# A change to a kernel

A Trainium2 kernel in raw Bass. Each change is traced through the code before it is run; then its result is given, and at the end why.

## The inputs

The reference program's inputs, by name, type and shape:

~~~text
x: float32 [625, 768]
src: int32 [10000]
dst: int32 [10000]
edge_type_34: int32 [10000]
edge_type_8: int32 [10000]
L0_gnn_W1: float32 [8, 768, 768]
L0_gnn_root1: float32 [768, 768]
L0_gnn_b1: float32 [768]
L0_gnn_W2: float32 [8, 768, 768]
L0_gnn_root2: float32 [768, 768]
L0_gnn_b2: float32 [768]
L1_gnn_W_rel: float32 [34, 768, 768]
L1_gnn_W_root: float32 [768, 768]
L1_gnn_b_rgcn: float32 [768]
L1_gnn_W_gcn: float32 [768, 768]
L1_gnn_b_gcn: float32 [768]
L2_gnn_W1: float32 [768, 768]
L2_gnn_a_src1: float32 [8, 96]
L2_gnn_a_dst1: float32 [8, 96]
L2_gnn_b1: float32 [768]
L2_gnn_W2: float32 [768, 768]
L2_gnn_a_src2: float32 [1, 768]
L2_gnn_a_dst2: float32 [1, 768]
L2_gnn_b2: float32 [768]
L3_gnn_W: float32 [64, 64]
L3_gnn_attn_l: float32 [1, 12, 64]
L3_gnn_attn_r: float32 [1, 12, 64]
L3_gnn_W_res: float32 [64, 64]
~~~

## The kernel

This version passes the check below. Parts that the changes do not touch are left out, as marked.

~~~python
from contextlib import ExitStack
import concourse.bass as bass
from concourse import mybir
ALU = mybir.AluOpType
ACT = mybir.ActivationFunctionType
AX = mybir.AxisListType
F32 = mybir.dt.float32
F32R = mybir.dt.float32r
F16 = mybir.dt.float16
I32 = mybir.dt.int32
P = 128
N, D, E = 625, 768, 10000
NG = -(-N // P)
NP = NG * P
LAST = N - (NG - 1) * P
KT = D // P
HALF = D // 2
EP, EC = 125, 80
NT = 84
R0, R1 = 8, 34
# ... lines 21 to 23 left out
TC = 2
TO = NG - TC
NVB = 8
NV = -(-(E // 171) // NVB) * NVB
GB = 6
RB = 8
MB = 4
GU = 2 * GB
CW = NP // 2
EPS = 1e-5
ds = bass.ds
def gnn_kernel(nc, a, out):
    ctx = ExitStack()
    with ctx:
        def sb(name, shape, dt=F32):
            return ctx.enter_context(nc.sbuf_tensor(name, shape, dt))
        def sem(name):
            return ctx.enter_context(nc.semaphore(name))
# ... lines 42 to 45 left out
        w_hi = sb("w_hi", [P, 2, KT, HALF], F32R)
        w_lo = sb("w_lo", [P, 2, KT, HALF], F32R)
        R = sb("R", [P, NG, 780])
# ... lines 49 to 52 left out
        raw = arena[:, 0:4608].rearrange("p (b k n) -> p b k n", b=2, k=KT)
        ust = arena[:, 4608:6528].rearrange("p (g n) -> p g n", g=NG)
        gat = arena[:, 6528:6528 + GB * D].rearrange("p (b n) -> p b n", b=GB)
# ... lines 56 to 66 left out
        onehot = sb("onehot", [P, MB, P])
# ... lines 68 to 80 left out
        oh_r = gat.rearrange("p b n -> p (b n)").bitcast(F16)[:, 0:NT * (R0 + R1)].rearrange("p (t n) -> p t n", t=NT)
        ctw = counts[0:R1, 1].rearrange("p g n -> p (g n)")
        has, rank, key, urow = (ctw[:, NP * i:NP * (i + 1)] for i in range(4))
        ov_f = ctw[0:1, NP * 4:NP * 4 + 4 * TO * R1].rearrange("p (a b) -> p a b", a=4)
        ov_cmp = gat[0:1].rearrange("p b n -> p (b n)").bitcast(F16)[:, 0:NV * TO * R1].rearrange("p (a b) -> p a b", a=NV)
        src_rows = h[:, 0:2 * TC, :]
        hc = [[t[:].rearrange("p k n -> p (k n)")[:, KT * TC * P * i:KT * TC * P * (i + 1)].rearrange("p (k n) -> p k n", k=KT)
# ... lines 88 to 96 stand in the diff
            for d in shape[1:]:
                n *= d
            t = R[:].rearrange("p g n -> p (g n)")[0:shape[0], at[0]:at[0] + n]
            at[0] += n
# ... lines 101 to 139 left out
        keyT = sb("keyT", [P, NG, R1])
        lidx = sb("lidx", [P, TC * R1], I32)
        vidx = sb("vidx", [P, 1], I32)
        urow_g = sb("urow_g", [P, GU])
        ubase = sb("ubase", [P, 2])
        nid = sb("nid", [P, NG], F16)
        ov = sb("ov", [1, 2, NV + 1], I32)
        kinv = sb("kinv", [P, NG, 64])
        ident = sb("ident", [P, P])
        iota = sb("iota", [P, P + 2])
        iota16 = sb("iota16", [P, NP + 1], F16)
# ... lines 151 to 168 left out
        ps = ctx.enter_context(nc.psum_tensor("ps", [P, 8, 512], F32))
# ... lines 170 to 173 left out
        h_d = nc.dram_tensor("h_d", [NP, D], F32, kind="Internal").ap()
        kinv_d = nc.dram_tensor("kinv_d", [NP, R0 + R1], F32, kind="Internal").ap()
        rows_d = nc.dram_tensor("rows_d", [3, 2 * H3, NP], F32, kind="Internal").ap()
        S = {n: sem(n) for n in (
            "x_in edges_in dve_nop w64_in consts vec_ok ln_var ln_std ln_h hT_tp hT_hi hT_lo "
            "w_hi w_lo steps evac pool_idx pool_nop msg_oh agg_pe acc_out "
            "srt_rs srt_ps srt_rhs srt_mm srt_tab cnt_oh cnt_pe k_inv kinv_st w_pr w_done "
            "key_ok key_tp ov_ok urow_st urow_ok u_zero l_oh l_pe l_ix h_st hc_tp hc_hi hc_lo "
            "v_in v_hi v_lo v_mm v_ev "
            "c_oh c_pe ct_tp ct_cp deg_ok deg_sq gcn_y gcn_mm gcn_ev x_ok ln_c ln_cc ct_ln cl_hi "
            "elu_v elu_m elu_e bd_z bd_tp bd_ok ft_mm ft_ev chain out_st").split()}
        w_in = [sem("w_in0"), sem("w_in1")]
# ... lines 186 to 192 stand in the diff
        A = [{m: sem(f"{m}_{n}") for m in ("al_ok row_tp row_cp row_st rs0 rd0 mx mx_ok cl_ok c_ok z_ok l_ok p_ok o_mm o_ev"
                                           + (" rs1 rd1 o_cp o_tp o_r" if n != 1 else "")).split()} for n in range(3)]
        FT_BANK = (0, 4, 6)
        HEADS = ((H2, C2), (1, D), (H3, C3))
# ... lines 197 to 199 left out
        Q_GCN = Q_L1 + 2 * (R1 + 1)
        Q_G1, Q_G2 = Q_GCN + 2, Q_GCN + 4
        Q_END = Q_G2 + 2
        Q_REL = Q_L1 + 2
        S_REL = NG * Q_REL
# ... lines 205 to 216 left out
            return [R1 // 2 * k + r for r in sides_at(R1 // 2, i)]
        ZR = 288
        ZN = 2 * 2 * (R0 - 1)
        assert ZN * ZR >= UMAIN - R0 * NP
# ... lines 221 to 229 stand in the diff
            return psf[:, ds(512 * g, 512)] if c0 == 0 else psf[:, ds(512 * NG + 256 * g, 256)]
        @block.sync
        def _(sp):
            sp.dma_start(x[:, 0:NG - 1, :], a["x"][0:(NG - 1) * P, :].rearrange("(g p) d -> p g d", p=P)).then_inc(S["x_in"], 16)
# ... lines 234 to 240 left out
            def load(it, o, src):
                sp.wait_ge(S["w_lo"], o + 2 * it + 1)
                sp.dma_start(raw[:, o % 2], src).then_inc(w_in[o % 2], 16)
            def halves(w, hf):
                return w[:, hf * HALF:(hf + 1) * HALF].rearrange("(k p) n -> p k n", p=P)
            def rel(w, r, hf):
                return w[ds(r, 1), :, hf * HALF:(hf + 1) * HALF].rearrange("r (k p) n -> p (r k) n", p=P)
            def store(it, o, r, hf):
                for g in range(NG):
                    sp.wait_ge(S["evac"], 5 * (o + 2 * it) + g + 3)
                    sp.dma_start(U[ds(r * NP + g * P, P), hf * HALF:(hf + 1) * HALF], ust[:, g, :]).then_inc(u_st[g], 16)
            def phase(Wr, root, o, nr, after):
                def pair(it):
                    for j in range(2):
                        load(it, o + 2 + j, rel(Wr, it + 1, j))
                        store(it, o + j, it, j)
                        f = 2 * it + j + (0 if o == Q_C1 else ZN // 2)
                        sp.dma_start(U[ds(f * ZR + R0 * NP, ZR), :].rearrange("r (c n) -> (r c) n", n=256).rearrange("(t p) n -> p t n", p=96),
                                     z16[0:96].bitcast(F32).unsqueeze(1).to_broadcast([96, ZR * D // 256 // 96, 256])
                                     ).then_inc(S["u_zero"], 16)
# ... lines 261 to 280 left out
            def vector(name, v):
# ... lines 282 to 288 left out
                sp.dma_start(vec[:, v % 2, :], src.partition_broadcast(P)).then_inc(v_in[v % 2], 16)
# ... lines 290 to 299 left out
            sp.dma_start(h_d.rearrange("(g p) d -> p g d", p=P), h[:]).then_inc(S["h_st"], 16)
            Wr = a["L1_gnn_W_rel"]
            sp.wait_ge(S["u_zero"], 16 * ZN)
            def store_rel(it, j):
                for g in range(TC):
                    sp.wait_ge(S["evac"], S_REL + 2 * TC * it + TC * j + g + 3)
                    sp.dma_start(U[ds(it * (TC * P) + UMAIN + g * P, P), j * HALF:(j + 1) * HALF],
# ... lines 307 to 325 stand in the diff
            vector("L1_gnn_b_gcn", 3)
            for k in range(2):
                load(0, Q_G1 + k, halves(a["L2_gnn_W1"], k))
            def spread(row, j, buf, done):
                sp.dma_start(buf[:, j, :], row.rearrange("o n -> (o n)").partition_broadcast(P)).then_inc(done, 16)
            def attention(n, v, bias):
# ... lines 332 to 341 left out
                def pair(it):
                    for j in range(2):
                        sp.wait_ge(s["row_cp"], 2 * (2 * it + j) + 2)
                        spread(rows_d[n, ds(2 * it + j + 2, 1), :], j, rowS, s[f"rs{j}"])
                    for j in range(2):
                        sp.wait_ge(s["z_ok"], 5 * (2 * it + j) + 5)
                        spread(rows_d[n, ds(2 * it + j + 2 + H, 1), :], j, rowD, s[f"rd{j}"])
# ... lines 349 to 368 left out
        def _(pool):
            pool.memset(x[:, NG - 1, :], 0.0).then_inc(S["consts"], 1)
            pool.memset(ident[:], 0.0).then_inc(S["consts"], 1)
# ... lines 372 to 376 left out
            pool.iota(nid[:], [[P, NG]], base=0, channel_multiplier=1, allow_small_or_imprecise_dtypes=True).then_inc(S["consts"], 1)
# ... lines 378 to 386 left out
            pool.iota(iota16[:], [[1, NP + 1]], base=0, channel_multiplier=0, allow_small_or_imprecise_dtypes=True).then_inc(S["consts"], 1)
            pool.iota(iota128[:], [[P, EC]], base=0, channel_multiplier=0, allow_small_or_imprecise_dtypes=True).then_inc(S["consts"], 1)
            def indices(table, it, j, k):
                pool.tensor_copy(ixb[:, j:j + GB], ix[:, table, ds(GU * it + j, GB)]).then_inc(S["pool_idx"], 1)
                pool.wait_ge(S["pool_idx"], NT // GB * k + 2 * it + j // GB + 1)
                pool.sem_inc(S["pool_nop"], 1)
            def gathers(phase):
                table = (0, 0, 3)[phase]
                for t in range(NT):
                    pool.wait_ge(S["agg_pe"], NT * phase + t + 1)
                    b = (NT * phase + t) % RB
                    pool.indirect_dma_start(out=ring[:, b, :], out_offset=None, in_=U[0:NP * (R0, R0, R1)[phase], :],
                                            in_offset=bass.IndirectOffsetOnAxis(ap=ix[:, table, t:t + 1], axis=0)).then_inc(g_in[b], 16)
            pool.wait_ge(S["srt_tab"], 1)
            pool.wait_ge(S["kinv_st"], 16)
            with pool.Fori(0, NT // GU) as it:
                for j in range(GU):
# ... lines 404 to 406 left out
                    pool.indirect_dma_start(out=kgat[:, j, :], out_offset=None, in_=kinv_d,
                                            in_offset=bass.IndirectOffsetOnAxis(ap=ixb[:, j:j + 1], axis=0)).then_inc(k_in[j // GB], 16)
# ... lines 409 to 412 left out
            pool.wait_ge(S["ov_ok"], 1)
# ... lines 414 to 416 left out
            pool.wait_ge(S["l_ix"], 1)
            pool.wait_ge(S["h_st"], 16)
            pool.wait_ge(S["hT_tp"], 3 * KT)
# ... lines 420 to 423 left out
            for b in range(R1 // 2):
                for j in range(2):
                    pool.wait_ge(S["hc_tp"], 6 * b + 3 * j + 3)
                    for g in range(TC):
# ... lines 428 to 433 stand in the diff
                    if b >= 2:
                        pool.wait_ge(S["urow_ok"], b - 1)
                    for k in range(GB):
                        pool.indirect_dma_start(out=urow_g[:, GB * (b % 2) + k:GB * (b % 2) + k + 1], out_offset=None, in_=urow_d,
                                                in_offset=bass.IndirectOffsetOnAxis(ap=ix[:, 1, GB * b + k:GB * b + k + 1], axis=0)).then_inc(k_in[b % 2], 16)
# ... lines 439 to 450 stand in the diff
                pool.wait_ge(v_st[j], n_ov * 16 + 16)
                pool.sem_inc(S["pool_nop"], 1)
            gathers(2)
        @block.scalar
        def _(act):
            cp, rl = ACT.Copy, ACT.Relu
            def split(it, o):
                act.wait_ge(w_in[o % 2], 16 * (it + o // 2 + 1))
                act.wait_ge(S["steps"], 5 * (o + 2 * it) + 5)
                act.activation(w_hi[:, o % 2], raw[:, o % 2], cp).then_inc(S["w_hi"], 1)
            def evac(it, o, g, dst, stored):
                s = 5 * (o + 2 * it) + g
                act.wait_ge(S["steps"], s + 11)
                if stored is not None:
                    act.wait_ge(u_st[g], stored)
                act.activation(dst, ps[:, (o + g) % 2, 0:HALF] if len(dst.shape) == 2 else
                               ps[:, (o + g) % 2, 0:HALF].rearrange("p (h c) -> p h c", h=dst.shape[1]), cp).then_inc(S["evac"], 1)
# ... lines 468 to 470 left out
            def transpose(k, fn):
                for kt in range(KT):
                    act.wait_ge(S["hT_tp"], KT * k + kt + 1)
                    b = 2 * (kt % 2)
                    act.activation(hT_hi[:, kt, :], psf[:, 512 * b:512 * b + NP], fn).then_inc(S["hT_hi"], 1)
            def phase(o, nr, st):
                def pair(it, first=False):
                    for j in range(2):
                        split(it, o + j + 1)
                        for g in range(NG):
                            evac(it, o + j, g, ust[:, g, :], None if first and j == 0 else 16 * (st + 2 * it + j))
                lo = 0
                if st == 0:
                    pair(0, True)
                    lo = 1
                with act.Fori(lo, nr) as it:
                    pair(it)
                for j in range(2):
                    split(0, o + 2 * nr + j + 1)
                    for g in range(NG):
                        evac(0, o + 2 * nr + j, g, R[:, g, j * HALF:(j + 1) * HALF], None)
# ... lines 492 to 497 stand in the diff
                    for g in range(NG):
                        evac(0, o + j, g, R[:, g, j * HALF:(j + 1) * HALF], None)
                for i in range(3):
                    hc_part(0, 0, i)
                def pair(it, last):
                    for rr in range(2):
                        for j in range(2):
                            end = last and rr == 1
                            if not (end and j == 1):
# ... lines 507 to 512 stand in the diff
                                act.wait_ge(u_st[TC * j + g], 16 * (2 * it + rr + st))
                                act.activation(ust[:, TC * j + g, :], ps[:, g, 0:HALF], cp).then_inc(S["evac"], 1)
                                if TC * j + g < 3 and not end:
                                    hc_part(it + rr, 1 - rr, TC * j + g)
                with act.Fori(0, R1 // 2 - 1) as it:
                    pair(it, False)
                pair(R1 // 2 - 1, True)
                act.wait_ge(S["evac"], S_REL + 2 * TC * R1 + 2)
                for j in range(2):
                    for g in range(TC):
                        act.dma_start(U[(R1 - 1) * TC * P + UMAIN + g * P:(R1 - 1) * TC * P + UMAIN + (g + 1) * P, j * HALF:(j + 1) * HALF],
# ... lines 524 to 551 stand in the diff
            act.sem_inc(S["evac"], 2)
            for j in range(2):
                act.sem_inc(v_st[j], 16)
            ln(0)
            split(0, 0)
            transpose(0, rl)
            phase(Q_C1, R0, ST_C1)
            transpose(1, rl)
# ... lines 560 to 564 left out
            for s in range(NG):
                act.wait_ge(S["ct_tp"], s + 1)
                b = 4 + 2 * (s % 2)
                act.activation(CT[:, s, :], psf[:, 512 * b:512 * b + NP], cp).then_inc(S["ct_cp"], 1)
# ... lines 569 to 583 left out
            def logs(n):
                if n == 0:
                    act.wait_ge(S["ct_ln"], 1)
                for t in range(NG):
                    act.activation(cl_hi[:, t, :], CT[:, t, :], cp).then_inc(S["cl_hi"], 1)
            def rows(n):
                H, s = HEADS[n][0], A[n]
                act.wait_ge(s["row_tp"], 1)
                act.activation(alT[0:2 * H, :], psf[0:2 * H, 1024:1024 + NP], cp).then_inc(s["row_cp"], 1)
            def head_rows(n, it, j, part):
# ... lines 594 to 597 left out
                act.activation(mrow[0:2, j, c], ps[0:2, 7, 0:c.stop - c.start], cp).then_inc(s["row_cp"], 1)
            def tiles_(n, out_tile):
                H, s = HEADS[n][0], A[n]
                def z(it, i):
# ... lines 602 to 605 left out
                    act.activation(zt[:, t, :], rowD[:, j % 2, :], rl,
                                   bias=AL[n][:, t, 3, ds(2 * it + j, 1)], scale=0.8).then_inc(s["z_ok"], 1)
                def e(it, i):
# ... lines 609 to 611 left out
                    act.activation(out_tile(i % 2, i % NG), zt[:, i % NG, :], ACT.Exp,
                                   bias=AL[n][:, i % NG, 2, ds(2 * it + i // NG, 1)]).then_inc(s["p_ok"], 1)
                def sums_copy(hd):
# ... lines 615 to 617 left out
                    act.activation(oT[0:c + 1, :].rearrange("p (b n) -> p b n", b=2), ps[0:c + 1, 2:4, 0:NP // 2], cp).then_inc(s["o_cp"], 1)
# ... lines 619 to 662 left out
            for i in range(2 * NG):
# ... lines 664 to 666 left out
                if i < NG:
                    act.activation(R[:, g, :].rearrange("p (h c) -> p h c", c=C3 + 1)[:, :, 0:C3],
                                   src.rearrange("p (h c) -> p h c", c=C3), cp).then_inc(S["ft_ev"], 1)
                else:
                    act.activation(h[:, g, :], src, cp).then_inc(S["ft_ev"], 1)
# ... lines 672 to 678 left out
        def _(dve):
# ... lines 680 to 701 left out
            def transpose(k, relu):
                for kt in range(KT):
                    dve.wait_ge(S["hT_hi"], KT * k + kt + 1)
                    b = 2 * (kt % 2)
                    src, hi = psf[:, 512 * b:512 * b + NP], hT_hi[:, kt, :].bitcast(F32)
                    if relu:
                        dve.scalar_tensor_tensor(hT_lo[:, kt, :], src, 0.0, hi, ALU.max, ALU.subtract).then_inc(S["hT_lo"], 1)
                    else:
                        dve.tensor_tensor(hT_lo[:, kt, :], src, hi, ALU.subtract).then_inc(S["hT_lo"], 1)
            def split(it, o):
                dve.wait_ge(S["w_hi"], o + 2 * it + 1)
                dve.tensor_tensor(w_lo[:, o % 2], raw[:, o % 2], w_hi[:, o % 2].bitcast(F32), ALU.subtract).then_inc(S["w_lo"], 1)
# ... lines 714 to 798 left out
            def c_side(part):
                def side(it, stride, o):
# ... lines 801 to 806 left out
                    dve.tensor_scalar(oh_s[:, o % 2, 0:n], iota16[:, 1 + CW * part:1 + CW * part + n], tab[:, 0, ds(t, 1)],
                                      None, ALU.is_equal).then_inc(S["c_oh"], 1)
                return side
            def messages(ph):
                with dve.Fori(0, NT // GU) as it:
                    for o in range(GU):
# ... lines 813 to 815 left out
                        dve.tensor_scalar(onehot[:, b, :], iota[:, 1:P + 1], tab[:, 1, ds(t, 1)], wgt[:, ph // 2, ds(t, 1)],
                                          ALU.is_equal, ALU.mult).then_inc(S["msg_oh"], 1)
            def sources():
# ... lines 819 to 825 left out
                dve.sem_inc(S["key_ok"], 1)
                counts_out(0)
            def keys():
                dve.wait_ge(S["key_tp"], 1)
                dve.tensor_copy(keyT[:].rearrange("p t r -> p (t r)"), ps[:, 3, 0:NG * R1])
                for k in range(TO):
                    ins = dve.tensor_scalar(ov_f[:, 0, R1 * k:R1 * (k + 1)], ps[0:1, 3, NG * R1:(NG + 1) * R1], float((TC + k) * P), None, ALU.is_gt)
                link(ins)
            def further_list():
                link(dve.tensor_tensor_scan(ov_f[:, 1, :], ov_f[:, 0, :], ov_f[:, 0, :], 0.0, ALU.add, ALU.max))
                link(dve.tensor_tensor(ov_cmp, ov_f[:, 1, :].unsqueeze(1).to_broadcast([1, NV, TO * R1]),
                                       iota[0:1, 0:NV].unsqueeze(2).to_broadcast([1, NV, TO * R1]), ALU.is_le))
                place, rel = ov_f[:, 2, 0:NV], ov_f[:, 3, 0:NV]
                link(dve.tensor_reduce(rel, ov_cmp, AX.X, ALU.add))
# ... lines 840 to 846 stand in the diff
                dve.wait_ge(S["l_pe"], r + 1)
                for g in range(NG):
                    ins = dve.tensor_scalar(oh_l[:, b, g, :], iota16[:, 1:TC * P + 1], keyT[:, g, ds(r, 1)], None, ALU.is_equal)
                ins.then_inc(S["l_oh"], 1)
            def hc_part(it, j, i):
                dve.wait_ge(S["hc_hi"], 6 * it + 3 * j + i + 1)
                dve.scalar_tensor_tensor(hc[j][1][:, 2 * i:2 * i + 2, :], ps[:, 7, :].rearrange("p (k n) -> p k n", k=2), 0.0,
                                         hc[j][0][:, 2 * i:2 * i + 2, :].bitcast(F32), ALU.max, ALU.subtract).then_inc(S["hc_lo"], 1)
            def bias(o, v, j):
                if j == 0:
                    dve.wait_ge(v_in[v % 2], 16 * (v // 2 + 1))
# ... lines 858 to 865 stand in the diff
                    hc_part(0, 0, i)
                bias(o, v, 1).then_inc(S["vec_ok"], 1)
                dve.wait_ge(S["vec_ok"], v + 1)
                for t in range(LEAD):
                    side(0, stride, t)
                def pair(it, sides, last=False):
                    for rr in range(2):
                        for j in range(2):
                            end = last and rr == 1
# ... lines 875 to 880 stand in the diff
                                if sides:
                                    for t in sides_at(stride, TC * (2 * rr + j) + g, 4 * TC):
                                        if not (isinstance(it, int) and stride * it + t + LEAD >= NT):
                                            side(it, stride, t + LEAD)
                lo = (NT - LEAD) // stride
# ... lines 886 to 913 stand in the diff
                def ahead(it, t):
                    if not (isinstance(it, int) and stride * it + t + LEAD >= NT):
                        side(it, stride, t + LEAD)
                def pair(it, sides):
                    for j in range(2):
                        split(it, o + j + 1)
                        if sides:
                            for i in range(5 * j, 5 * j + 5):
                                for t in sides_at(stride, i):
                                    ahead(it, t)
                lo = 0
                if side:
# ... lines 926 to 943 left out
                    dve.wait_ge(S["l_pe"], R1 + 2)
                    dve.tensor_copy(lidx[:], ps[:, 7, 0:TC * R1]).then_inc(S["l_ix"], 1)
# ... lines 946 to 972 left out
            def counts_out(part):
                dve.wait_ge(S["c_pe"], NT * (part + 1) + 2)
                dve.tensor_copy(C[:, :, CW * part:CW * (part + 1)], ps[:, 2:2 + NG, 0:CW]).then_inc(S["acc_out"], 1)
            def sums_out(ph, into_x):
# ... lines 977 to 982 left out
                ins.then_inc(S["acc_out"], 1)
            dve.wait_ge(S["consts"], 14)
            dve.sem_inc(S["w_lo"], 2)
            dve.sem_inc(S["w_done"], 2)
            dve.sem_inc(S["hc_lo"], 1)
            dve.sem_inc(S["v_lo"], 2)
# ... lines 989 to 1001 left out
            dve.sem_inc(S["bd_ok"], 1)
# ... lines 1003 to 1009 left out
            dve.wait_ge(S["acc_out"], 3)
# ... lines 1011 to 1016 left out
            dve.wait_ge(S["acc_out"], 5)
            link(dve.tensor_reduce(deg[:], C, AX.X, ALU.add))
            link(dve.tensor_scalar(deg[:], deg[:], 1.0, None, ALU.add))
            dve.sem_inc(S["deg_ok"], 1)
# ... lines 1021 to 1028 left out
            dve.wait_ge(v_in[1], 32)
            dve.tensor_tensor(x[:], x[:], vec[:, 1, :].unsqueeze(1).to_broadcast([P, NG, D]), ALU.add).then_inc(S["vec_ok"], 1)
            dve.wait_ge(S["vec_ok"], 4)
            dve.wait_ge(S["evac"], 5 * (Q_GCN + 2) + 2)
# ... lines 1033 to 1128 left out
            def all_heads(n, put, steps, beside=None):
                H = HEADS[n][0]
                def pair(it, first, last):
                    for i in range(2 * NG):
                        logits(n, it, i)
                        if i % NG < 3 and not last:
                            maximum(n, it + 1, i // NG, ((0, 1), (2, 3), (4,))[i % NG])
                        if i == 3 and not first:
                            head_out(n, it - 1, 1, put, steps)
                        if i == NG + 3:
                            head_out(n, it, 0, put, steps)
# ... lines 1140 to 1219 left out
        def _(pe):
            def transpose(k, half_done=None):
                for kt in range(KT):
                    b = 2 * (kt % 2)
                    if half_done is not None and kt % (KT // 2) == 0:
                        pe.wait_ge(half_done, kt // (KT // 2) + 1)
                    if kt >= 2:
                        pe.wait_ge(S["hT_lo"], KT * k + kt - 1)
                    for g in range(NG):
                        ins = pe.transpose(psf[:, 512 * b + P * g:512 * b + P * (g + 1)], h[:, g, P * kt:P * (kt + 1)], ident[:])
                    ins.then_inc(S["hT_tp"], 1)
            def step(it, o, g):
                s = 5 * (o + 2 * it) + g
                if g == 0:
                    pe.wait_ge(S["w_lo"], o + 2 * it + 3)
                pe.wait_ge(S["evac"], s + 1)
                acc = ps[:, (o + g) % 2, 0:HALF]
                product(acc, (hT_hi, hT_lo), o % 2, slice(P * g, P * (g + 1))).then_inc(S["steps"], 1)
# ... lines 1238 to 1244 left out
            def clear(i, banks):
                if i:
                    pe.wait_ge(S["acc_out"], i)
# ... lines 1248 to 1251 left out
            def c_side(part):
                def side(it, stride, o):
# ... lines 1254 to 1260 left out
                    pe.matmul(bank(g, CW), oh_d[:, b, :], oh_s[:, b, 0:CW], start=False, stop=True, skip_group_check=True).then_inc(S["c_pe"], 1)
                return side
            def messages(ph, q, i):
                pe.wait_ge(S["evac"], 5 * q + 2)
# ... lines 1265 to 1289 left out
            def phase(o, nr, stride=0, side=None):
                def pair(it, sides):
                    for j in range(2):
                        for g in range(NG):
                            step(it, o + j, g)
                            if sides:
                                for t in sides_at(stride, 5 * j + g):
                                    if not (isinstance(it, int) and stride * it + t >= NT):
                                        side(it, stride, t)
# ... lines 1299 to 1313 left out
                if o == Q_C1:
                    pair(0, False)
                    def steps(k0, k1):
                        for k in range(k0, k1):
                            step(0, o + 2 + k // NG, k % NG)
# ... lines 1319 to 1337 left out
            def keys():
                pe.wait_ge(S["key_ok"], 1)
                pe.wait_ge(S["acc_out"], 2)
                for g in range(NG):
                    pe.transpose(ps[:, 3, R1 * g:R1 * (g + 1)], key[:, P * g:P * (g + 1)], ident[0:R1, 0:R1])
                pe.transpose(ps[0:1, 3, R1 * NG:R1 * (NG + 1)], rank[:, NP - 1:NP], ident[0:R1, 0:R1]).then_inc(S["key_tp"], 1)
                pe.matmul(ps[:, 7, :], z16[:, 0:P], z16[:], start=True, stop=True)
            def node_list(r, b):
                pe.wait_ge(S["l_oh"], r + 1)
                for k in range(TC):
                    for g in range(NG):
                        ins = pe.matmul(ps[:, 7, TC * r + k:TC * r + k + 1], oh_l[:, b, g, P * k:P * (k + 1)], nid[:, g:g + 1],
                                        start=False, stop=True, skip_group_check=True)
                ins.then_inc(S["l_pe"], 1)
            def product(acc, part, j, kt_rows):
                n = 0
                for kt in range(KT):
                    hi, lo = (t[:, kt, kt_rows] for t in part)
                    for l, r in ((hi, w_hi), (hi, w_lo), (lo, w_hi)):
# ... lines 1357 to 1362 stand in the diff
                        pe.wait_ge(hc_in[j], 16 * TC * it + 16 * TC)
                    pe.wait_ge(S["hc_lo"], 6 * it + 3 * j + i + 1)
                    for k in range(2):
                        kt = 2 * i + k
                        for g in range(TC):
                            ins = pe.transpose(ps[:, 7, P * (TC * k + g):P * (TC * k + g + 1)],
                                               src_rows[:, TC * j + g, P * kt:P * (kt + 1)], ident[:])
                    ins.then_inc(S["hc_tp"], 1)
                for j in range(2):
# ... lines 1372 to 1379 stand in the diff
                            for g in range(TC):
                                k = TC * (2 * rr + j) + g
                                if g == 0:
                                    pe.wait_ge(S["w_lo"], Q_REL + 4 * it + 2 * rr + j + 3)
                                if j + g == 0:
                                    pe.wait_ge(S["hc_lo"], 6 * it + 3 * rr + 4)
                                pe.wait_ge(S["evac"], S_REL + 4 * TC * it + k + 1)
# ... lines 1387 to 1392 stand in the diff
                lo = NT // stride
                with pe.Fori(0, lo) as it:
                    pair(it, True)
                with pe.Fori(lo, R1 // 2 - 1) as it:
                    pair(it, False)
                pair(R1 // 2 - 1, False, True)
# ... lines 1399 to 1425 stand in the diff
            pe.wait_ge(S["consts"], 14)
            pe.wait_ge(S["ln_h"], NG)
            transpose(0)
            pe.wait_ge(S["w64_in"], 64)
            for k in range(2):
                ins = pe.transpose(ps[:, 4, 64 * k:64 * k + 64], w64[:, k, :], ident[0:64, 0:64])
# ... lines 1432 to 1435 left out
            pe.wait_ge(S["hT_lo"], KT)
            phase(Q_C1, R0)
            messages(0, Q_C2, 0)
            pe.wait_ge(S["acc_out"], 1)
            transpose(1)
            pe.wait_ge(S["hT_lo"], 2 * KT)
            clear(1, range(2, 8))
            phase(Q_C2, R0, 18, c_side(0))
            pe.wait_ge(S["l_ix"], 1)
# ... lines 1445 to 1447 left out
            pe.wait_ge(S["hT_lo"], 3 * KT)
# ... lines 1449 to 1452 left out
            pe.wait_ge(S["acc_out"], 5)
# ... lines 1454 to 1461 left out
            pe.wait_ge(S["hT_lo"], 4 * KT)
# ... lines 1463 to 1467 left out
            for i in range(2 * NG):
# ... lines 1469 to 1474 left out
                pe.matmul(acc, ident[:], R[:, j, cols], start=False, stop=True).then_inc(S["gcn_mm"], 1)
            pe.wait_ge(S["ln_h"], 3 * NG)
            transpose(4)
            pe.wait_ge(S["hT_lo"], 5 * KT)
# ... lines 1479 to 1511 left out
            def tiles_(n):
                H, c = HEADS[n]
                s = A[n]
                for m, v in (("o_mm", 2), ("o_tp", 1), ("o_ev", 2)):
                    pe.sem_inc(s[m], v)
# ... lines 1517 to 1542 left out
            for n in range(3):
                pe.sem_inc(A[n]["p_ok"], 10)
# ... lines 1545 to 1550 left out
            pe.wait_ge(S["hT_lo"], 6 * KT)
# ... lines 1552 to 1607 left out
~~~

## The check

Each version is built for the chip and then run in the instruction-level simulator with its race detector on. The run must end, and the outputs must be finite and agree with the reference within bounds. A version can fail by a data race, a semaphore race, a deadlock, NaN or inf, wrong values, a read of memory that it has not written, or a refusal by the build. The simulator fills memory that was never written with NaN and refuses most reads of bytes that still belong to an earlier tile. The race detector takes semaphore waits and drains, with what follows from them, as order. Queue order serves between TensorE's matmuls and transposes, except in the row-tile case below; on another engine it does not order a compute instruction's write after an earlier compute instruction's read, whatever the distance. It also counts as data races, when nothing orders them, two engines on one PSUM bank and 32-partition quadrant, reads included; two matmuls from different row tiles of one tiling mode into one bank and quadrant; and two Pool instructions in which different Q7 cores both read or both write the same 16 partitions, the cores being counted from each operand's start partition. A wait on an engine's compute instruction covers its earlier compute instructions. Most reads of SBUF or PSUM bytes last written under another tensor's name are refused, padding included.

## Change 1, to the kernel above

~~~diff
--- before.py
+++ after.py
@@ -88,9 +88,9 @@
                for t in (hT_hi, hT_lo)] for i in range(2)]
         hv_hi, hv_lo = (t[:].rearrange("p k n -> p (k n)")[:, 0:KT * P].rearrange("p (k n) -> p k n", k=KT)
                         for t in (hT_hi, hT_lo))
-        ohl = gat.rearrange("p b n -> p (b n)").bitcast(F16)
+        oh_v = onehot[:].rearrange("p b n -> p (b n)").bitcast(F16)[:, 0:NG * P].rearrange("p (t n) -> p t n", t=NG)
+        raw_v = [gat.rearrange("p b n -> p (b n)").rearrange("p (b k n) -> p b k n", b=2, k=KT), raw]
         oh_l = h[:].rearrange("p g d -> p (g d)").bitcast(F16)[:, 0:2 * NG * TC * P].rearrange("p (b t n) -> p b t n", b=2, t=NG)
-        oh_v = ohl[:, 0:NG * P].rearrange("p (t n) -> p t n", t=NG)
         at = [0]
         def edge(shape, dt=F32):
             n = 1
@@ -186,7 +186,7 @@
         v_in = [sem("v_in0"), sem("v_in1")]
         u_st = [sem(f"u_st{g}") for g in range(NG)]
         hc_in = [sem("hc_in0"), sem("hc_in1")]
-        vw_in = [sem("vw_in0"), sem("vw_in1")]
+        vw_in = [[sem(f"vw_in{k}{j}") for j in range(2)] for k in range(2)]
         v_st = [sem(f"v_st{j}") for j in range(2)]
         k_in = [sem("k_in0"), sem("k_in1")]
         g_in = [sem(f"g_in{b}") for b in range(RB)]
@@ -221,9 +221,11 @@
         def each_further(eng, n_ov, steps):
             with eng.Fori(0, NV // NVB) as b:
                 with eng.If(b * NVB < n_ov):
-                    with eng.Fori(0, NVB) as i:
-                        with eng.If(b * NVB + i < n_ov):
-                            steps(b * NVB + i)
+                    with eng.Fori(0, NVB // 2) as i:
+                        for k in range(2):
+                            c = b * NVB + i * 2 + k
+                            with eng.If(c < n_ov):
+                                steps(c, k, b * (NVB // 2) + i)
         def sums(c0, g=None):
             if g is None:
                 return ps[:, 0:NG, :] if c0 == 0 else psf[:, 512 * NG:512 * NG + 256 * NG].rearrange("p (g n) -> p g n", g=NG)
@@ -307,19 +309,25 @@
                                  ust[:, TC * j + g, :]).then_inc(u_st[TC * j + g], 16)
             for j in range(2):
                 load(0, Q_REL + j, rel(Wr, 0, j))
+            sp.wait_ge(S["ov_ok"], 1)
+            n_ov = sp.value_load(ov[0:1, 0, NV:NV + 1], min_val=0, max_val=NV)
+            r_first = sp.value_load(ov[0:1, 0, 0:1], min_val=0, max_val=R1 - 1)
+            for j in range(2):
+                sp.dma_start(raw_v[0][:, j], rel(Wr, r_first, j)).then_inc(vw_in[0][j], 16)
             with sp.Fori(0, R1 - 1) as it:
                 for j in range(2):
                     load(it, Q_REL + 2 + j, rel(Wr, it + 1, j))
                     store_rel(it, j)
+            def further_w(c, k, q):
+                with sp.If(c + 1 < n_ov):
+                    r = sp.value_load(ov[0:1, 0, ds(c + 1, 1)], min_val=0, max_val=R1 - 1)
+                    for j in range(2):
+                        if k == 0:
+                            sp.wait_ge(S["w_lo"], Q_REL + 2 * R1 + 1 + j)
+                        sp.wait_ge(S["v_lo"], 2 * c + j + 1)
+                        sp.dma_start(raw_v[1 - k][:, j], rel(Wr, r, j)).then_inc(vw_in[1 - k][j], 16)
+            each_further(sp, n_ov, further_w)
             sp.wait_ge(S["w_lo"], Q_REL + 2 * R1 + 2)
-            sp.wait_ge(S["ov_ok"], 1)
-            n_ov = sp.value_load(ov[0:1, 0, NV:NV + 1], min_val=0, max_val=NV)
-            def further_w(c):
-                r = sp.value_load(ov[0:1, 0, ds(c, 1)], min_val=0, max_val=R1 - 1)
-                for j in range(2):
-                    sp.wait_ge(S["v_lo"], 2 * c + j + 1)
-                    sp.dma_start(raw[:, j], rel(Wr, r, j)).then_inc(vw_in[j], 16)
-            each_further(sp, n_ov, further_w)
             sp.wait_ge(S["v_lo"], n_ov * 2 + 2)
             for k in range(2):
                 load(0, Q_GCN + k, halves(a["L1_gnn_W_gcn"], k))
@@ -428,6 +436,10 @@
                         pool.indirect_dma_start(out=src_rows[:, TC * j + g, :], out_offset=None, in_=h_d,
                                                 in_offset=bass.IndirectOffsetOnAxis(ap=lidx[:, 2 * TC * b + TC * j + g:2 * TC * b + TC * j + g + 1],
                                                                                     axis=0)).then_inc(hc_in[j], 16)
+                if b == 0:
+                    pool.wait_ge(S["l_ix"], 2)
+                    pool.indirect_dma_start(out=h[:, 2 * TC, :], out_offset=None, in_=h_d,
+                                            in_offset=bass.IndirectOffsetOnAxis(ap=vidx[:], axis=0)).then_inc(S["v_in"], 16)
                 if 0 < b <= NT // GB:
                     urow_out(b - 1)
                 if b < NT // GB:
@@ -439,12 +451,14 @@
             pool.wait_ge(S["urow_ok"], NT // GB)
             pool.wait_ge(S["ov_ok"], 1)
             n_ov = pool.value_load(ov[0:1, 0, NV:NV + 1], min_val=0, max_val=NV)
-            def further_rows(c):
-                pool.wait_ge(S["l_ix"], c + 2)
-                pool.sem_inc(S["pool_nop"], 1)
-                pool.indirect_dma_start(out=h[:, 0, :], out_offset=None, in_=h_d,
-                                        in_offset=bass.IndirectOffsetOnAxis(ap=vidx[:], axis=0)).then_inc(S["v_in"], 16)
+            def further_rows(c, k, q):
+                with pool.If(c + 1 < n_ov):
+                    pool.wait_ge(S["l_ix"], c + 3)
+                    pool.sem_inc(S["pool_nop"], 1)
+                    pool.indirect_dma_start(out=h[:, 2 * TC, :], out_offset=None, in_=h_d,
+                                            in_offset=bass.IndirectOffsetOnAxis(ap=vidx[:], axis=0)).then_inc(S["v_in"], 16)
             each_further(pool, n_ov, further_rows)
+            pool.wait_ge(S["v_lo"], 4)
             for g in range(2 * TC):
                 pool.wait_ge(u_st[g], 16 * (ST_L1 + R1))
             for j in range(2):
@@ -492,6 +506,14 @@
             def hc_part(it, j, i):
                 act.wait_ge(S["hc_tp"], 6 * it + 3 * j + i + 7)
                 act.activation(hc[j][0][:, 2 * i:2 * i + 2, :], ps[:, 7, :].rearrange("p (k n) -> p k n", k=2), rl).then_inc(S["hc_hi"], 1)
+            def further_hi(k, q, j):
+                act.wait_ge(vw_in[k][j], 16 * q + 16)
+                act.activation(w_hi[:, j], raw_v[k][:, j], cp).then_inc(S["v_hi"], 1)
+            def further_part(c):
+                for i in range(2):
+                    act.wait_ge(S["hc_tp"], 3 * R1 + 6 + 2 * c + i + 1)
+                    act.activation(hv_hi[:, 3 * i:3 * i + 3, :], ps[:, 2 + i, 0:HALF].rearrange("p (k n) -> p k n", n=P),
+                                   rl).then_inc(S["hc_hi"], 1)
             def relations(o, st):
                 for j in range(2):
                     split(0, o + j + 1)
@@ -507,6 +529,10 @@
                                 act.wait_ge(w_in[1 - j], 16 * (2 * it + rr + j + Q_REL // 2 + 1))
                                 act.wait_ge(S["steps"], S_REL + 4 * TC * it + TC * (2 * rr + j) + 10)
                                 act.activation(w_hi[:, 1 - j], raw[:, 1 - j], cp).then_inc(S["w_hi"], 1)
+                            else:
+                                further_part(0)
+                                act.wait_ge(S["steps"], S_REL + 4 * TC * it + TC * (2 * rr + j) + 10)
+                                further_hi(0, 0, 0)
                             for g in range(TC):
                                 k = TC * (2 * rr + j) + g
                                 act.wait_ge(S["steps"], S_REL + 4 * TC * it + k + 11)
@@ -524,28 +550,27 @@
                                       ust[:, TC * j + g, :]).then_inc(u_st[TC * j + g], 16)
                 act.sem_inc(S["evac"], S_SKIP)
             def further():
+                further_hi(0, 0, 1)
                 for g in range(2 * TC):
                     act.wait_ge(u_st[g], 16 * (ST_L1 + R1))
                 act.wait_ge(S["ov_ok"], 1)
                 n_ov = act.value_load(ov[0:1, 0, NV:NV + 1], min_val=0, max_val=NV)
-                def tile(c):
-                    for j in range(2):
-                        act.wait_ge(vw_in[j], 16 * c + 16)
-                        act.activation(w_hi[:, j], raw[:, j], cp).then_inc(S["v_hi"], 1)
-                        if j == 0:
-                            for i in range(2):
-                                act.wait_ge(S["hc_tp"], 3 * R1 + 6 + 2 * c + i + 1)
-                                act.activation(hv_hi[:, 3 * i:3 * i + 3, :], ps[:, 2 + i, 0:HALF].rearrange("p (k n) -> p k n", n=P),
-                                               rl).then_inc(S["hc_hi"], 1)
+                def tile(c, m, q):
                     r = act.value_load(ov[0:1, 0, ds(c, 1)], min_val=0, max_val=R1 - 1)
                     k = act.value_load(ov[0:1, 1, ds(c, 1)], min_val=0, max_val=TO - 1)
                     for j in range(2):
                         act.wait_ge(S["v_mm"], 2 * c + j + 1)
                         act.wait_ge(v_st[j], 16 * c + 16)
-                        act.activation(ust[:, j, :], ps[:, j, 0:HALF], cp).then_inc(S["v_ev"], 1)
+                        act.activation(ust[:, j, :], ps[:, 4 + j, 0:HALF], cp).then_inc(S["v_ev"], 1)
+                        if j == 0:
+                            with act.If(c + 1 < n_ov):
+                                further_hi(1 - m, q + m, 0)
                     for j in range(2):
-                        act.wait_ge(S["v_ev"], 2 * c + j + 1)
+                        act.wait_ge(S["v_ev"], 2 * c + j + 3)
                         act.dma_start(U[ds(r * (TO * P) + k * P, P), j * HALF:(j + 1) * HALF], ust[:, j, :]).then_inc(v_st[j], 16)
+                    with act.If(c + 1 < n_ov):
+                        further_part(c + 1)
+                        further_hi(1 - m, q + m, 1)
                 each_further(act, n_ov, tile)
                 split(0, Q_GCN)
             act.wait_ge(S["consts"], 14)
@@ -840,7 +865,7 @@
                 link(dve.tensor_scalar(place, rel, float(R1), None, ALU.is_ge))
                 link(dve.scalar_tensor_tensor(place, rel, 2.0 * R1, place, ALU.is_ge, ALU.add))
                 link(dve.scalar_tensor_tensor(rel, place, -float(R1), rel, ALU.mult, ALU.add))
-                dve.tensor_copy(ov[:, 0, 0:NV], rel)
+                dve.tensor_scalar(ov[:, 0, 0:NV], rel, float(R1 - 1), None, ALU.min)
                 dve.tensor_copy(ov[:, 1, 0:NV], place)
                 dve.tensor_copy(ov[:, 0, NV:NV + 1], ov_f[:, 1, TO * R1 - 1:TO * R1]).then_inc(S["ov_ok"], 1)
             def list_one_hot(r, b):
@@ -858,8 +883,27 @@
                 dve.wait_ge(S["evac"], 5 * (o + j + 1) + 2)
                 rh = R[:, :, j * HALF:(j + 1) * HALF]
                 return dve.tensor_tensor(rh, rh, vec[:, v % 2, j * HALF:(j + 1) * HALF].unsqueeze(1).to_broadcast([P, NG, HALF]), ALU.add)
+            def further_one_hot(c):
+                r = dve.value_load(ov[0:1, 0, ds(c, 1)], min_val=0, max_val=R1 - 1)
+                k = dve.value_load(ov[0:1, 1, ds(c, 1)], min_val=0, max_val=TO - 1)
+                for g in range(NG):
+                    ins = dve.tensor_scalar(oh_v[:, g, :], iota16[:, ds(k * P + TC * P + 1, P)], keyT[:, g, ds(r, 1)], None, ALU.is_equal)
+                ins.then_inc(S["l_oh"], 1)
+            def further_index(c):
+                dve.wait_ge(S["l_pe"], R1 + c + 3)
+                dve.tensor_copy(vidx[:], ps[:, 6, CW:CW + 1]).then_inc(S["l_ix"], 1)
+            def further_lo(c, k, j):
+                dve.wait_ge(S["v_hi"], 2 * c + j + 1)
+                dve.tensor_tensor(w_lo[:, j], raw_v[k][:, j], w_hi[:, j].bitcast(F32), ALU.subtract).then_inc(S["v_lo"], 1)
+            def further_part(c):
+                for i in range(2):
+                    dve.wait_ge(S["hc_hi"], 3 * R1 + 2 * c + i + 1)
+                    dve.scalar_tensor_tensor(hv_lo[:, 3 * i:3 * i + 3, :], ps[:, 2 + i, 0:HALF].rearrange("p (k n) -> p k n", n=P), 0.0,
+                                             hv_hi[:, 3 * i:3 * i + 3, :].bitcast(F32), ALU.max, ALU.subtract).then_inc(S["hc_lo"], 1)
             def relations(o, v, stride, side):
                 split(0, o + 1)
+                further_one_hot(0)
+                further_index(0)
                 bias(o, v, 0)
                 split(0, o + 2)
                 for i in range(3):
@@ -875,6 +919,9 @@
                             if not (end and j == 1):
                                 dve.wait_ge(S["w_hi"], Q_REL + 4 * it + 2 * rr + j + 2)
                                 dve.tensor_tensor(w_lo[:, 1 - j], raw[:, 1 - j], w_hi[:, 1 - j].bitcast(F32), ALU.subtract).then_inc(S["w_lo"], 1)
+                            else:
+                                further_part(0)
+                                further_lo(0, 0, 0)
                             for g in range(TC):
                                 if TC * j + g < 3 and not end:
                                     hc_part(it + rr, 1 - rr, TC * j + g)
@@ -886,28 +933,21 @@
                 with dve.Fori(0, lo) as it:
                     pair(it, True)
                 pair(lo, True)
-                with dve.Fori(lo + 1, R1 // 2 - 1) as it:
+                pair(lo + 1, False)
+                counts_out(1)
+                for it in range(lo + 2, R1 // 2 - 1):
                     pair(it, False)
                 pair(R1 // 2 - 1, False, True)
-                counts_out(1)
+                further_lo(0, 0, 1)
             def further():
                 n_ov = dve.value_load(ov[0:1, 0, NV:NV + 1], min_val=0, max_val=NV)
-                def tile(c):
-                    r = dve.value_load(ov[0:1, 0, ds(c, 1)], min_val=0, max_val=R1 - 1)
-                    k = dve.value_load(ov[0:1, 1, ds(c, 1)], min_val=0, max_val=TO - 1)
-                    for g in range(NG):
-                        ins = dve.tensor_scalar(oh_v[:, g, :], iota16[:, ds(k * P + TC * P + 1, P)], keyT[:, g, ds(r, 1)], None, ALU.is_equal)
-                    ins.then_inc(S["l_oh"], 1)
-                    dve.wait_ge(S["l_pe"], R1 + c + 3)
-                    dve.tensor_copy(vidx[:], ps[:, 6, 0:1]).then_inc(S["l_ix"], 1)
-                    for j in range(2):
-                        dve.wait_ge(S["v_hi"], 2 * c + j + 1)
-                        dve.tensor_tensor(w_lo[:, j], raw[:, j], w_hi[:, j].bitcast(F32), ALU.subtract).then_inc(S["v_lo"], 1)
-                        if j == 0:
-                            for i in range(2):
-                                dve.wait_ge(S["hc_hi"], 3 * R1 + 2 * c + i + 1)
-                                dve.scalar_tensor_tensor(hv_lo[:, 3 * i:3 * i + 3, :], ps[:, 2 + i, 0:HALF].rearrange("p (k n) -> p k n", n=P), 0.0,
-                                                         hv_hi[:, 3 * i:3 * i + 3, :].bitcast(F32), ALU.max, ALU.subtract).then_inc(S["hc_lo"], 1)
+                def tile(c, m, q):
+                    further_one_hot(c + 1)
+                    further_index(c + 1)
+                    with dve.If(c + 1 < n_ov):
+                        further_lo(c + 1, 1 - m, 0)
+                        further_part(c + 1)
+                        further_lo(c + 1, 1 - m, 1)
                 each_further(dve, n_ov, tile)
                 split(0, Q_GCN)
             def phase(o, nr, v, stride=0, side=None):
@@ -1357,6 +1397,18 @@
                         ins = pe.matmul(acc, l, r[:, j, kt, :], start=(n == 0), stop=(n == 3 * KT - 1))
                         n += 1
                 return ins
+            def further_index(c):
+                pe.wait_ge(S["l_oh"], R1 + c + 1)
+                for g in range(NG):
+                    ins = pe.matmul(ps[:, 6, CW:CW + 1], oh_v[:, g, :], nid[:, g:g + 1], start=(g == 0), stop=(g == NG - 1))
+                ins.then_inc(S["l_pe"], 1)
+            def further_turned(c):
+                pe.wait_ge(S["v_in"], 16 * c + 16)
+                pe.wait_ge(S["hc_lo"], 3 * R1 + 2 * c + 1)
+                for kt in range(KT):
+                    ins = pe.transpose(ps[:, 2 + kt // 3, P * (kt % 3):P * (kt % 3 + 1)], h[:, 2 * TC, P * kt:P * (kt + 1)], ident[:])
+                    if kt % 3 == 2:
+                        ins.then_inc(S["hc_tp"], 1)
             def relations(stride, side):
                 def hc_part(it, j, i):
                     if i == 0:
@@ -1372,8 +1424,10 @@
                     for g in range(NG):
                         step(0, Q_L1 + j, g)
                 pe.wait_ge(S["l_ix"], 1)
+                further_index(0)
                 for i in range(3):
                     hc_part(0, 0, i)
+                pe.wait_ge(S["l_ix"], 2)
                 def pair(it, sides, last=False):
                     for rr in range(2):
                         for j in range(2):
@@ -1387,6 +1441,9 @@
                                 product(ps[:, g, 0:HALF], hc[rr], j, slice(P * g, P * (g + 1))).then_inc(S["steps"], 1)
                                 if TC * j + g < 3 and not (last and rr == 1):
                                     hc_part(it + rr, 1 - rr, TC * j + g)
+                                if last and rr == 1 and TC * j + g == TC - 1:
+                                    pe.wait_ge(S["acc_out"], 4)
+                                    further_turned(0)
                                 if sides:
                                     for t in sides_at(stride, k, 4 * TC):
                                         side(it, stride, t)
@@ -1399,27 +1456,21 @@
                 pe.wait_ge(S["evac"], S_REL + 2 * TC * R1 + 2)
                 pe.sem_inc(S["steps"], S_SKIP)
             def further():
-                pe.wait_ge(S["evac"], 5 * Q_GCN + 2)
                 n_ov = pe.value_load(ov[0:1, 0, NV:NV + 1], min_val=0, max_val=NV)
-                def tile(c):
-                    pe.wait_ge(S["l_oh"], R1 + c + 1)
-                    for g in range(NG):
-                        ins = pe.matmul(ps[:, 6, 0:1], oh_v[:, g, :], nid[:, g:g + 1], start=(g == 0), stop=(g == NG - 1))
-                    ins.then_inc(S["l_pe"], 1)
-                    pe.wait_ge(S["v_in"], 16 * c + 16)
-                    pe.wait_ge(S["hc_lo"], 3 * R1 + 2 * c + 1)
-                    for kt in range(KT):
-                        ins = pe.transpose(ps[:, 2 + kt // 3, P * (kt % 3):P * (kt % 3 + 1)], h[:, 0, P * kt:P * (kt + 1)], ident[:])
-                        if kt % 3 == 2:
-                            ins.then_inc(S["hc_tp"], 1)
+                def tile(c, m, q):
+                    further_index(c + 1)
                     pe.wait_ge(S["hc_lo"], 3 * R1 + 2 * c + 3)
                     for j in range(2):
                         pe.wait_ge(S["v_lo"], 2 * c + j + 3)
-                        product(ps[:, j, 0:HALF], (hv_hi, hv_lo), j, slice(0, P)).then_inc(S["v_mm"], 1)
+                        product(ps[:, 4 + j, 0:HALF], (hv_hi, hv_lo), j, slice(0, P)).then_inc(S["v_mm"], 1)
+                    with pe.If(c + 1 < n_ov):
+                        further_turned(c + 1)
                 each_further(pe, n_ov, tile)
-                pe.wait_ge(S["v_ev"], n_ov * 2)
+                pe.wait_ge(S["v_ev"], n_ov * 2 + 2)
+                pe.wait_ge(S["l_ix"], n_ov + 2)
             pe.sem_inc(S["l_pe"], 2)
             pe.sem_inc(S["hc_tp"], 6)
+            pe.sem_inc(S["v_ev"], 2)
             pe.sem_inc(S["steps"], 10)
             pe.sem_inc(S["c_pe"], 2)
             pe.sem_inc(S["agg_pe"], RB)
~~~

### Trace

1. Hunks in order.
 - `oh_v` moves from `gat` to `onehot`; `raw_v` pairs `gat` with `raw`.
 - `vw_in` becomes 2x2 semaphores.
 - `each_further` unrolls by two and passes `c`, `k`, `q`.
 - SP fetches tile 0's weight into `gat` before the relation loop, then tile c+1 during tile c.
 - Pool gathers rows into `h[:, 4]`, with tile 0 at b == 0.
 - ACT and DVE place part of tile 0's work in the last relation.
 - `ov` row 0 is capped at R1-1.
 - `counts_out(1)` moves forward.
 - PE puts the index in bank 6 column CW, the turned rows in banks 2 and 3, and the products in banks 4 and 5. `v_ev` starts at 2.

2. Sizes. `oh_v` takes 5*128 = 640 F16 of 4*128*2 = 1024. `raw_v[0]` takes 2*6*384 = 4608 F32, exactly GB*D. No SBUF tensor grows. NV = 64, so the inner loop makes 4 trips of two: c = 8b+2i+k and q = 4b+i, giving c = 2q+k.

3. Can entries past the list give a bad register? A place past the list has rel = TO*R1 = 102, place = 2, rel = 102-68 = 34, capped to 33. The `iota16` slice starts at 2*128+257 = 513 and ends at 641 = NP+1. Both loads are in bounds while n_ov is below 64. A real list of 64 would read index NV; `E//171` = 58, rounded up to 64, points to a smaller count.

4. Can SP overwrite a live weight? `further_lo(c, k, j)` brings `v_lo` to 2c+j+3. Tile c+1 takes the buffer of tile c-1, whose read ends at 2c+j+1, the value SP waits for. The first use of `raw` adds `w_lo` >= Q_REL+2*R1+1+j, and the last relation weights reach exactly those values. For `gat`, SP waits `ov_ok`, after the reduction that reads `ov_cmp`. Other aliases of the arena are in lines left out; the SP program has by then stored `h`, so it is past the second message phase.

5. Do the weight counts match? Tile 0 waits `vw_in[0][j]` >= 16. Tile 1 is `further_hi(1, 0, j)`, 16 on the other pair. Tile 2, from c=1, is `further_hi(0, 1, j)`, 32 on pair 0. Each is the right load, and each semaphore has one DMA in flight.

6. Is `w_hi[:, 0]` free during the last relation? ACT waits `steps` >= S_REL+4*TC*16+TC*3+10, which covers both j=0 products of rr=1. `w_hi[:, 1]` is written in `further`, after ACT has evacuated every j=1 product. Later, slot 0 is refilled after `v_mm` 2c+1 and slot 1 after 2c+2. DVE writes `w_lo` only after `v_hi`. Closed.

7. `hv_hi` and `hv_lo` overlap `hc[0]`. The last relation, 33, uses `hc[1]`. `further_turned(0)` follows rr=1 products on PE, and the Trainium skill's TensorE page says matmuls complete in program order, so `hc_tp` covers the `hc[0]` reads. Its count is 6+3*34+2c+i+1, as ACT waits. `hc_lo` starts at 1, so 3*R1+2c+1 means all earlier parts are read and +3 means both of tile c's are.

8. PSUM bank 6. `further_index(0)` uses `start=True` in a bank where `c_side` accumulates with `start=False`. Does it wipe counts? The skill's PSUM page says the flag clears bits over the bank and leaves the data. `further_index(0)` stands before `pair`, where the sides run, so no part-1 count is there yet. The first side matmul then overwrites all 128 partitions of columns 0 to CW and sets the bits, and later ones add. The result matches accumulation onto a cleared bank.
 DVE reads column CW before `l_ix` reaches 2, and PE waits for 2 before `pair`. Between them PE writes only bank 7. No collision.

9. Banks 2 to 5. PE waits `acc_out` 4 before `further_turned(0)`, so `counts_out(1)` has read. Banks 2 and 3 are then guarded by `hc_lo`. The ACT read of bank 2+i precedes DVE's through `hc_hi`. For banks 4 and 5, PE has no `v_ev` wait per tile. Can product c+1 hit ACT's read of tile c? PE waits `hc_lo` 3*R1+2(c+1)+3, which needs ACT's `further_part(c+1)`, issued after both evacuations of tile c. Closed by that chain.

10. `counts_out(1)` and progress. With NT//stride side trips on PE and `lo = (NT-LEAD)//stride` on DVE, DVE waits after `pair(lo+1)`, having already supplied weights through that pair. PE can finish its last side trip without more from DVE. The stride is left out; the unrolled rest covers the same trips if lo+1 is below 16.

11. `vidx`, `oh_v` and `h[:, 4]`. DVE writes the index of c+1 after `l_pe` R1+c+4. PE raises that after `further_turned(c)`, which waited `v_in` 16c+16, so the gather has finished with `vidx` and its rows are turned. Pool's next gather waits `l_ix` c+3, after the same chain, so `h[:, 4]` is free. At b == 0 Pool has waited `h_st` and `hT_tp` 3*KT. The initial 6 of `hc_tp` meets both `hc_tp` waits of b == 0, and `l_ix` 2 needs only work that comes before `hc_part`: no cycle. `oh_v` is rewritten only after `l_pe`, and `messages(2)` starts after the last such wait.

12. Removed wait on `evac` 5*Q_GCN+2 in PE: banks 0 and 1 are no longer used by tiles, and `relations` still waits for its own evacuations. PE's register load of n_ov follows its waits on later DVE work.

13. n_ov = 0. Tile 0 is prepared regardless. `v_lo` reaches 4, and Pool waits for that. SP waits only 2, and ACT's `split(0, Q_GCN)` could overwrite `w_hi[:, 0]` while DVE still reads it in `further_lo(0, 0, 0)`. No printed wait orders this. With n_ov >= 1, ACT's `v_mm` waits cover it through PE's `v_lo` wait. With 10000 edges over 34 relations (about 294 each, against 256 listed sources) and 625 nodes, some relation probably overflows, though the data are not given.

14. Tail: PE waits `v_ev` 2*n_ov+2 and `l_ix` n_ov+2; both totals are reached exactly. DMA stores wait `v_ev` 2c+j+3, matching the initial 2.

15. The riskiest access is the started index matmul in the counts' bank, closed by `pe.wait_ge(S["l_ix"], 2)` and its place before the first side. The residual risks are hidden aliases of `gat` or `h[:, 4]` and an empty further list. No printed line gives a certain failure, so a pass is forecast.

Verdict before the run: it passes the check (chance of passing: 75 in 100).

### Result

The version passed the check.

## Why change 1 passed

A near version failed with a data race:

~~~text
PsumBankConflict: PSUM bank conflict (core 0): PE WRITE(ps) and the earlier DVE READ(ps) both use PSUM bank 6, partitions 0-31, and nothing orders them: the earlier instruction is DVE instruction #1232 and engine PE is only synchronized with DVE instructions through #1231.
Prior Instruction I-6618 : DVE TensorCopy wait:S[l_pe]>=R[DVE_tmp_6615] out=[dt.int32@vidx_set:[[1, 128], [1, 1]]] in=[dt.float32@ps_set+3072:[[4096, 128], [1, 1]]]  update:S[l_ix]++1
[cut]
~~~

From that version to this one:

~~~diff
--- before.py
+++ after.py
@@ -892,5 +892,5 @@
             def further_index(c):
                 dve.wait_ge(S["l_pe"], R1 + c + 3)
-                dve.tensor_copy(vidx[:], ps[:, 6, 0:1]).then_inc(S["l_ix"], 1)
+                dve.tensor_copy(vidx[:], ps[:, 6, CW:CW + 1]).then_inc(S["l_ix"], 1)
             def further_lo(c, k, j):
                 dve.wait_ge(S["v_hi"], 2 * c + j + 1)
@@ -1401,5 +1401,5 @@
                 pe.wait_ge(S["l_oh"], R1 + c + 1)
                 for g in range(NG):
-                    ins = pe.matmul(ps[:, 6, 0:1], oh_v[:, g, :], nid[:, g:g + 1], start=(g == 0), stop=(g == NG - 1))
+                    ins = pe.matmul(ps[:, 6, CW:CW + 1], oh_v[:, g, :], nid[:, g:g + 1], start=(g == 0), stop=(g == NG - 1))
                 ins.then_inc(S["l_pe"], 1)
             def further_turned(c):
@@ -1468,4 +1468,5 @@
                 each_further(pe, n_ov, tile)
                 pe.wait_ge(S["v_ev"], n_ov * 2 + 2)
+                pe.wait_ge(S["l_ix"], n_ov + 2)
             pe.sem_inc(S["l_pe"], 2)
             pe.sem_inc(S["hc_tp"], 6)
~~~

The weakest place is the end of `further()`. Each tile calls `further_index(c + 1)` on PE and DVE, the last one included, so the final call makes an index that no tile uses. In its tile loop Pool waits for an index only under `pool.If(c + 1 < n_ov)`, and DVE's final copy of bank 6 into `vidx` has no other waiter inside the loop. PE's `v_ev` wait covers ACT's reads, the last of them in banks 4 and 5, and not this DVE copy.

`pe.wait_ge(S["l_ix"], n_ov + 2)` closes it: `lidx` gives one increment, `further_index(0)` one, the tiles `n_ov`, so the value is met exactly when the last copy is done.

The near version lacks that wait; its other difference, the index in column 0 instead of column CW, orders nothing, since both columns are in bank 6. Its message names `ps_set+3072` (6*512), bank 6, and the `vidx` copy with a register wait value, so a copy inside the tile loop. PE was synchronised only through #1231, likely the one-hot's last write, and the copy is #1232. The PE write is not printed in full; it is likely the first later use of bank 6.

The deciding rule comes from the check and the message: two engines on one bank and quadrant, reads included, need an order. The PSUM page of the Trainium skill agrees and describes it as a hardware error on trn2.

The trace in hindsight. Right outcome, but the deciding wait was only counted. Step 14 finds that `n_ov+2` is "reached exactly" and never says that it guards the last index read of bank 6; step 15 names another access as riskiest.

Step 7 is false in "`further_turned(0)` follows rr=1 products": at `TC * j + g == TC - 1` it follows the two of j = 0, and the two of j = 1 come after it. The conclusion on `hc[0]` stands, since its products belong to rr = 0.

Step 13's race for an empty list is in the passing version by the printed waits, not run: the near message's register wait shows that tiles ran on these inputs. Steps 4 and 10 rest on left-out aliases and the stride; the pass settles them for the simulator only.

To carry over. When a pipelined loop prepares one item beyond its last use, check that the producer of the next write to that PSUM bank waits for the final, unused read, since the consumer's usual wait is skipped there.
